# A change to a kernel

A Trainium2 kernel in Tile for eight cores. Each change is traced through the code before it is run; then its result is given, and at the end why.

## The inputs

From the reference program:

~~~python
kernel_name = 'mk_adaln_d1_jaxref_r8_4522d5'
~~~

The reference program's inputs, by name, type and shape, before any split over the cores:

~~~text
L0_attn_x: bfloat16 [4, 512, 128]
L0_attn_Wq: bfloat16 [128, 128]
L0_attn_bq: bfloat16 [128]
L0_attn_Wk: bfloat16 [128, 128]
L0_attn_bk: bfloat16 [128]
L0_attn_Wv: bfloat16 [128, 128]
L0_attn_bv: bfloat16 [128]
L0_attn_Wo: bfloat16 [128, 128]
L0_attn_bo: bfloat16 [128]
L0_attn_gamma: bfloat16 [128]
L0_attn_beta: bfloat16 [128]
L0_ffn_gate_w: bfloat16 [128, 8]
L0_ffn_gate_b: bfloat16 [8]
L0_ffn_w1: bfloat16 [8, 128, 512]
L0_ffn_b1: bfloat16 [8, 512]
L0_ffn_w2: bfloat16 [8, 512, 128]
L0_ffn_b2: bfloat16 [8, 128]
L0_ffn_ln_g: bfloat16 [128]
L0_ffn_ln_b: bfloat16 [128]
L0_c: bfloat16 [4, 128]
L0_wmod: bfloat16 [128, 768]
~~~

## The kernel

This version passes the check below.

~~~python
import numpy as np
import ml_dtypes
from concourse import mybir
import concourse.bass as bass
import concourse.tile as tile
F = mybir.ActivationFunctionType
A = mybir.AluOpType
ET = mybir.EngineType
BF = mybir.dt.bfloat16
F32 = mybir.dt.float32
GROUPS = [list(range(8))]
EPS = 1e-5
TEMP = 0.9
SCALE = 1.0 / float(np.sqrt(8.0))
NEG = -1.0e37
def input_shard_spec():
    return {
        "L0_attn_x": (("core_a", "core_b"), None, None),
        "L0_c": (("core_a", "core_b"), None),
    }
def _consts():
    p = np.arange(128)
    ident = np.eye(128)
    ones_v = np.zeros((128, 4, 32))
    for v in range(4):
        ones_v[:, v, 8 * v : 8 * v + 8] = 1.0
    qmask = np.zeros((128, 4))
    for v in range(4):
        qmask[:, v] = (p // 8) % 4 == v
    ind = np.zeros((128, 4, 128))
    for c in range(4):
        ind[c, c] = ind[32 + c, c] = 1.0
    return np.concatenate([ident, qmask, ones_v.reshape(128, 128), ind.reshape(128, 512)], axis=1)
def _masks():
    p = np.arange(128)
    kc, kp = p // 64, p % 64
    q = np.arange(64)
    return np.stack([np.where(2 * kp[:, None] + kc[:, None] <= 2 * q[None, :] + par, 0.0, NEG) for par in range(2)])
def kernel(tc, ins, outs):
    nc = tc.nc
    x, out = ins["L0_attn_x"], outs[0]
    w1, w2 = ins["L0_ffn_w1"], ins["L0_ffn_w2"]
    P = 128
    cst_np = _consts().astype(ml_dtypes.bfloat16)
    NCST = cst_np.shape[1]
    cst_d = nc.inline_tensor(cst_np, name="cst")
    msk_d = nc.inline_tensor(_masks().astype(ml_dtypes.bfloat16), name="msk")
    idf_d = nc.inline_tensor(np.eye(128, dtype=np.float32), name="idf")
    with (
        tc.sbuf_pool(name="c", bufs=1) as cp,
        tc.sbuf_pool(name="wk", bufs=2) as wk,
        tc.sbuf_pool(name="big", bufs=3) as bp,
        tc.psum_pool(name="ps", bufs=1) as pp,
        tc.manual_schedule(engines={ET.PE, ET.Activation, ET.DVE, ET.Pool, ET.SP}),
    ):
        spare = []
        def ps_S():
            if spare:
                spare.append(spare.pop(0))
                return spare[-1]
            return pp.tile([P, 1024], F32, name="S", tag="S", bufs=2)
        def ps_m(shape, dt=F32, name="m"):
            return pp.tile(shape, dt, name=name, tag="m", bufs=2)
        held = []
        def ps_acc(i):
            return held[i] if held else pp.tile([P, 512], F32, name="po", tag=("O", "Sm")[i], bufs=1)
        def sb(shape, dt, name):
            return cp.tile(shape, dt, name=name)
        fin = [sb([P, 128], BF, f"fin{t}") for t in range(2)]
        every = [sb([P, 8, 128], BF, f"every{t}") for t in range(2)]
        xa = sb([P, 2, 256], BF, "xa")
        cst = sb([P, NCST], BF, "cst")
        ccol = sb([P, 1], BF, "ccol")
        bq = sb([P, 1], F32, "bq")
        mask = sb([P, 64], BF, "mask")
        wq, wkk, wv, wo = (sb([P, 128], BF, n) for n in ("wq", "wkk", "wv", "wo"))
        wmod = sb([P, 768], BF, "wmod")
        bv = sb([P, 128], BF, "bv")
        rows = sb([P, 4, 128], BF, "rows")
        bo = sb([1, 128], BF, "bo")
        gwf = sb([P, 8], F32, "gwf")
        gbr = sb([P, 8], F32, "gbr")
        b1t = sb([36, 4, 128], BF, "b1t")
        b2 = sb([8, 128], BF, "b2")
        w1s = sb([P, 8, 512], BF, "w1s")
        w2s = sb([P, 8, 4, 128], BF, "w2s")
        idf = sb([P, 128], F32, "idf")
        xo = sb([P, 2, 128], BF, "xo")
        def rowb(name):
            return ins[name][:].partition_broadcast(P)
        def colv(ap):
            return ap.rearrange("(p o) -> p o", o=1)
        nc.scalar.preload_act_table_set("natural_log_exp_and_others")
        nc.sync.dma_start(out=xa[:], in_=x[0].rearrange("(h p c) d -> p h (c d)", h=2, c=2))
        nc.scalar.dma_start(out=ccol[:], in_=colv(ins["L0_c"][0, :]))
        nc.scalar.dma_start(out=wmod[:], in_=ins["L0_wmod"][:, :])
        nc.scalar.dma_start(out=cst[:, 0:260], in_=cst_d[:, 0:260])
        pid_sp = nc.sync.partition_id()
        par_sp = pid_sp % 2
        nc.sync.dma_start(out=mask[:].unsqueeze(1), in_=msk_d.rearrange("r k q -> k r q")[:, bass.ds(par_sp, 1), :])
        nc.gpsimd.dma_start(out=wkk[:], in_=ins["L0_attn_Wk"][:, :])
        nc.gpsimd.dma_start(out=wq[:], in_=ins["L0_attn_Wq"][:, :])
        nc.gpsimd.dma_start(out=bq[:], in_=colv(ins["L0_attn_bq"][:]))
        nc.gpsimd.dma_start(out=wv[:], in_=ins["L0_attn_Wv"][:, :])
        nc.gpsimd.dma_start(out=bv[:], in_=rowb("L0_attn_bv"))
        nc.sync.dma_start(out=rows[:, 0, :], in_=rowb("L0_attn_gamma"))
        nc.sync.dma_start(out=rows[:, 1, :], in_=rowb("L0_attn_beta"))
        xv = x[0].rearrange("(t p r) d -> p t r d", t=2, r=2)
        nc.sync.dma_start(out=xo[:].unsqueeze(2), in_=xv[:, :, bass.ds(par_sp, 1), :])
        nc.sync.dma_start(out=wo[:], in_=ins["L0_attn_Wo"][:, :])
        nc.sync.dma_start(out=bo[:], in_=ins["L0_attn_bo"][:].rearrange("(o d) -> o d", o=1))
        nc.sync.dma_start(out=w1s[:], in_=w1[:, :, :].rearrange("e d f -> d e f"))
        nc.sync.dma_start(out=cst[0:36, 260:], in_=cst_d[0:36, 260:])
        b1v = ins["L0_ffn_b1"][:, :].rearrange("(g h) (c p) -> h c g p", h=2, c=4)
        for hh in range(2):
            nc.sync.dma_start(out=b1t[32 * hh : 32 * hh + 4], in_=b1v[hh])
        nc.sync.dma_start(out=idf[:], in_=idf_d[:, :])
        nc.sync.dma_start(out=b2[:], in_=ins["L0_ffn_b2"][:, :])
        nc.gpsimd.dma_start(out=gwf[:], in_=ins["L0_ffn_gate_w"][:, :])
        nc.gpsimd.dma_start(out=gbr[:], in_=rowb("L0_ffn_gate_b"))
        nc.sync.dma_start(out=rows[:, 2, :], in_=rowb("L0_ffn_ln_g"))
        nc.sync.dma_start(out=rows[:, 3, :], in_=rowb("L0_ffn_ln_b"))
        nc.sync.dma_start(out=w2s[:], in_=w2[:, :, :].rearrange("e (c p) d -> p e c d", c=4))
        ident = cst[:, 0:128]
        qmask = cst[:, 128:132]
        onesv = cst[:, 132:260].rearrange("p (v m) -> p v m", v=4)
        ind = cst[:, 260:772]
        dz = sb([P, 512], BF, "dz")
        nc.vector.memset(dz[:], 0.0)
        epst = sb([P, 1], F32, "epst")
        nc.vector.memset(epst[:], EPS)
        vz = sb([P, 4, 544], BF, "vz")
        nc.vector.memset(vz[:], 0.0)
        onec = sb([P, 1], BF, "onec")
        nc.vector.memset(onec[:], 1.0)
        sel = sb([P, 16, 128], F32, "sel")
        ones = sb([1, 128], BF, "ones")
        nc.vector.memset(ones[:], 1.0)
        zt = [sb([P, 128], BF, f"zt{t}") for t in range(2)]
        mhalf = sb([P, 2], F32, "mhalf")
        nc.vector.memset(mhalf[:], -0.5)
        warm = pp.tile([P, 512], F32, name="warm", tag="O", bufs=1)
        def dummy(n):
            for _ in range(n):
                nc.tensor.matmul(warm[:], dz[:, 0:128], dz[:], start=True, stop=True)
        pid_pe = nc.tensor.partition_id()
        par_pe = pid_pe % 2
        dummy(6)
        def ln_stats(src, n, tag):
            st = wk.tile([P, n, 6], F32, name="st" + tag)
            for i in range(n):
                nc.vector.bn_stats(st[:, i, :], src(i))
            return st
        def ln_aggr(st, n, tag):
            mv = wk.tile([P, n, 2], F32, name="mv" + tag)
            for i in range(n):
                nc.vector.bn_aggr(mv[:, i, :], st[:, i, :])
            return mv
        def ln_rows(src, n, tag):
            return ln_aggr(ln_stats(src, n, tag), n, tag)
        def rstd_act(mv, n, tag):
            ln = wk.tile([P, n], F32, name="ln" + tag)
            rs = wk.tile([P, n], F32, name="rs" + tag)
            nc.scalar.activation(ln[:], mv[:, :, 1], F.Ln, bias=epst[:])
            nc.scalar.activation(rs[:], ln[:], F.Exp, scale=-0.5)
            return rs
        def rstd_pool(mv, n, tag):
            rs = wk.tile([P, n], F32, name="rs" + tag)
            ve = wk.tile([P, n], F32, name="ve" + tag)
            nc.vector.tensor_scalar(ve[:], mv[:, :, 1], EPS, None, op0=A.add)
            nc.gpsimd.tensor_tensor(rs[:], ve[:], mhalf[:, 0:n], op=A.pow)
            return rs
        hT = sb([P, 2, 2, 2, 64], BF, "hT")
        kT = sb([P, 2, 2, 128], BF, "kT")
        qT = sb([P, 4, 2, 128], BF, "qT")
        cf = sb([P, 4], F32, "cf")
        silu = sb([P, 1], BF, "silu")
        modc = sb([P, 4], F32, "modc")
        pm = ps_m([P, 4], name="pm")
        sa, ca1, sbc, cb1 = (modc[:, i : i + 1] for i in range(4))
        def xrow(h):
            return lambda i: xa[:, h, 128 * i : 128 * i + 128]
        def z_op(z, h, mv, rs):
            for i in range(2):
                nc.vector.tensor_scalar(z[:, i, :], xrow(h)(i), mv[:, i, 0:1], rs[:, i : i + 1], op0=A.subtract, op1=A.mult)
        nc.scalar.activation(cf[:, 0:1], ccol[:], F.Exp, scale=-1.0)
        mv0 = ln_rows(xrow(0), 2, "a0")
        nc.vector.tensor_scalar(cf[:, 1:2], cf[:, 0:1], 1.0, None, op0=A.add)
        rs0 = rstd_act(mv0, 2, "a0")
        nc.vector.reciprocal(cf[:, 2:3], cf[:, 1:2])
        nc.vector.tensor_tensor(silu[:], ccol[:], cf[:, 2:3], op=A.mult)
        for i, ch in enumerate((0, 1, 3, 4)):
            nc.tensor.matmul(pm[:, i : i + 1], wmod[:, 128 * ch : 128 * ch + 128], silu[:], start=True, stop=True)
        z0 = wk.tile([P, 2, 128], BF, name="z")
        z_op(z0, 0, mv0, rs0)
        nc.vector.tensor_copy(modc[:, 0::2], pm[:, 0::2])
        nc.vector.tensor_scalar(modc[:, 1::2], pm[:, 1::2], 1.0, None, op0=A.add)
        def h_half(h, z):
            pt = ps_m([P, 2, 128], BF, name="pt")
            for i in range(2):
                nc.tensor.transpose(pt[:, i, :], z[:, i, :], ident)
            nc.vector.tensor_scalar(
                hT[:, h].rearrange("d j c i -> d c j i"), pt[:].rearrange("d c (j i) -> d c j i", j=2), ca1, sa, op0=A.mult, op1=A.add
            )
        def fill(ap, k, start=True):
            for i in range(k):
                nc.tensor.matmul(ap, dz[:, 0:128], dz[:, 0 : ap.shape[-1]], start=start and i == 0, stop=True, skip_group_check=True)
        pk1 = []
        def k_half(h, eng, k=0):
            pk = ps_m([P, 256], name="pk")
            fill(pk[:], k)
            nc.tensor.matmul(pk[:], wkk[:], hT[:, h].rearrange("d j c i -> d (j c i)"), start=True, stop=True)
            if eng is None:
                pk1.append(pk)
            elif eng == "act":
                nc.scalar.activation(kT[:, h].rearrange("d c p -> d (c p)"), pk[:], F.Copy)
            else:
                nc.vector.tensor_copy(kT[:, h].rearrange("d c p -> d (c p)"), pk[:])
        def q_half(h):
            pq = ps_m([P, 128], name="pq")
            hv = hT[:, h].rearrange("d j c i -> d j (c i)")
            nc.tensor.matmul(pq[:].rearrange("e (j i) -> e j i", j=2), wq[:], hv[:, :, bass.ds(par_pe * 64, 64)], start=True, stop=True)
            nc.vector.scalar_tensor_tensor(
                qT[:, :, h, :],
                pq[:].unsqueeze(1).to_broadcast([P, 4, 128]),
                bq[:],
                qmask.unsqueeze(2).to_broadcast([P, 4, 128]),
                op0=A.add,
                op1=A.mult,
            )
        def v_half(h):
            pv = ps_m([P, 2, 128], name="pv")
            for i in range(2):
                nc.tensor.matmul(pv[:, i, :], hT[:, h, i].rearrange("d c i -> d (c i)"), wv[:], start=True, stop=True)
            for i in range(2):
                dst = vz[:, 2 * h + i, :].rearrange("p (v x) -> p v x", x=136)[:, :, 0:128].rearrange("p v (g m) -> p v g m", g=4)[:, :, :, 0:8]
                nc.vector.tensor_tensor(
                    dst,
                    pv[:, i, :].rearrange("p (g v d) -> p v g d", g=4, v=4),
                    bv[:].rearrange("p (g v d) -> p v g d", g=4, v=4),
                    op=A.add,
                )
        vzm = vz[:, :, 0:512].rearrange("p j (v g m) -> p j v g m", v=4, g=4)
        st1 = wk.tile([P, 2, 6], F32, name="sta1")
        nc.vector.bn_stats(st1[:, 0, :], xrow(1)(0))
        h_half(0, z0)
        dummy(1)
        nc.vector.bn_stats(st1[:, 1, :], xrow(1)(1))
        mv1 = ln_aggr(st1, 2, "a1")
        k_half(0, "act")
        q_half(0)
        steps = [(t, j, gp) for t in range(2) for j in range(2 + 2 * t) for gp in range(2)]
        S_of, P_of, O_of = {}, {}, {}
        def width(t, j):
            return 64 if j == 2 * t + 1 else 128
        def alloc_S(n):
            t, j, gp = steps[n]
            w = width(t, j)
            diag = j >= 2 * t
            S = ps_S()
            if w == 128:
                Sv = S[:].rearrange("k (g v q) -> k g v q", g=2, v=4)
            else:
                Sv = S[:].rearrange("k (g x) -> k g x", g=2)[:, :, 0:256].rearrange("k g (v q) -> k g v q", v=4)
            if diag:
                for g2 in range(2):
                    nc.tensor.matmul(
                        Sv[:, g2, :, 0:64], ident, mask[:].unsqueeze(1).to_broadcast([P, 4, 64]), start=True, stop=False, skip_group_check=True
                    )
            S_of[n] = Sv
        def emit_S(n):
            t, j, gp = steps[n]
            w = width(t, j)
            q0 = 128 - w
            diag = j >= 2 * t
            if n not in S_of:
                alloc_S(n)
            Sv = S_of[n]
            for g2 in range(2):
                g = 2 * gp + g2
                lh = kT[32 * g : 32 * g + 32, j // 2, j % 2, :]
                nc.tensor.matmul(Sv[:, g2], lh, qT[32 * g : 32 * g + 32, :, t, q0:], start=not diag, stop=True, skip_group_check=True)
        def emit_exp(n):
            t, j, gp = steps[n]
            w = width(t, j)
            pT = bp.tile([P, 2, 4, w], BF, name="pT", tag=f"pT{w}", bufs=6)
            nc.scalar.activation(pT[:], S_of.pop(n), F.Exp, scale=SCALE)
            P_of[n] = pT
        def emit_PV(t, j, n, vs=range(4)):
            w = width(t, j)
            q0 = 128 - w
            if j == 0 and 0 in vs:
                O_of[t] = (ps_acc(0), ps_acc(1))
            po, psm = O_of[t]
            pts = [P_of[n - 1], P_of[n]]
            last = j == 2 * t + 1
            for v in vs:
                st = j == 0 and v == 0
                en = last and v == 3
                for g in range(4):
                    nc.tensor.matmul(
                        po[32 * g : 32 * g + 32, q0:128], vzm[:, j, v, g, :], pts[g // 2][:, g % 2, v, :], start=st, stop=en, skip_group_check=True
                    )
                for g in range(4):
                    nc.tensor.matmul(
                        psm[32 * g : 32 * g + 32, q0:128], onesv[:, v, :], pts[g // 2][:, g % 2, v, :], start=st, stop=en, skip_group_check=True
                    )
        G1 = sb([P, 128], F32, "G1")
        B1 = sb([P, 128], F32, "B1")
        G3 = sb([P, 128], F32, "G3")
        B3 = sb([P, 128], F32, "B3")
        xb = sb([P, 2, 128], F32, "xb")
        x1 = sb([P, 2, 128], F32, "x1")
        x1b = sb([P, 2, 128], F32, "x1b")
        pg = sb([P, 2, 8], F32, "pg")
        pgT = sb([8, 2, 128], BF, "pgT")
        acc = [sb([P, 128], F32, f"acc{t}") for t in range(2)]
        accb = [sb([P, 128], F32, f"accb{t}") for t in range(2)]
        sg = sb([P, 2, 128], F32, "sg")
        gg = sb([P, 2, 128], F32, "gg")
        gr = sb([P, 2, 128], F32, "gr")
        silub = sb([P, 128], BF, "silub")
        silo = sb([P, 128], BF, "silo")
        def mod_rows_a():
            nc.gpsimd.tensor_tensor(cf[:, 3:4], ccol[:], cf[:, 2:3], op=A.mult)
            nc.gpsimd.tensor_copy(silub[:], cf[:, 3:4].to_broadcast([P, 128]))
            nc.gpsimd.tensor_tensor(silo[:], cf[:, 3:4].to_broadcast([P, 128]), silub[:], op=A.subtract)
        def mod_rows_b():
            pr = ps_m([P, 2, 128], name="pr")
            for i, ch in enumerate((2, 5)):
                nc.tensor.matmul(pr[:, i, :], silub[:], wmod[:, 128 * ch : 128 * ch + 128], start=True, stop=False)
                nc.tensor.matmul(pr[:, i, :], silo[:], wmod[:, 128 * ch : 128 * ch + 128], start=False, stop=True)
            nc.vector.tensor_copy(gr[:], pr[:])
        def clamp_lo(i):
            g, s_, o = gr[:, i, :], sg[:, i, :], gg[:, i, :]
            nc.gpsimd.tensor_scalar(s_, g, 0.0, 0.5, op0=A.is_ge, op1=A.subtract)
            nc.gpsimd.tensor_tensor(o, g, s_, op=A.mult)
        def clamp_hi(i):
            s_, o = sg[:, i, :], gg[:, i, :]
            nc.gpsimd.tensor_scalar(o, o, 0.125, 4.0, op0=A.max, op1=A.mult)
            nc.gpsimd.tensor_tensor(o, o, s_, op=A.mult)
        def mod_rows_c():
            clamp_lo(0)
            clamp_hi(0)
            nc.gpsimd.tensor_tensor(G1[:], gg[:, 0, :], rows[:, 0, :], op=A.mult)
            nc.gpsimd.tensor_tensor(B1[:], gg[:, 0, :], rows[:, 1, :], op=A.mult)
            for t in range(2):
                nc.gpsimd.tensor_tensor(xb[:, t, :], xo[:, t, :], B1[:], op=A.add)
        def mod_rows_d():
            nc.gpsimd.tensor_tensor(G3[:], gg[:, 1, :], rows[:, 2, :], op=A.mult)
            nc.gpsimd.tensor_tensor(B3[:], gg[:, 1, :], rows[:, 3, :], op=A.mult)
        rr = [sb([P, 128], F32, f"rr{t}") for t in range(2)]
        py_of, oT_of = {}, {}
        def norm(t, first=False):
            po, psm = O_of[t]
            oT_of[t] = wk.tile([P, 128], BF, name="oT")
            if t == 0:
                po_s, sm_s = wk.tile([P, 128], F32, name="po_s"), wk.tile([P, 128], F32, name="sm_s")
                nc.vector.tensor_copy(sm_s[:], psm[:, 0:128])
                nc.vector.tensor_copy(po_s[:], po[:, 0:128])
                if first:
                    nc.vector.tensor_copy(kT[:, 1].rearrange("d c p -> d (c p)"), pk1[0][:])
                nc.vector.reciprocal(rr[t][:], sm_s[:])
                po = po_s
            else:
                lns = wk.tile([P, 128], F32, name="lns")
                nc.scalar.activation(lns[:], psm[:, 0:128], F.Ln)
                nc.scalar.activation(rr[t][:], lns[:], F.Exp, scale=-1.0)
            nc.vector.tensor_tensor(oT_of[t][:], po[:, 0:128], rr[t][:], op=A.mult)
        lgs = [sb([P, 8], F32, f"lg{t}") for t in range(2)]
        nbs = [sb([P, 1], F32, f"nb{t}") for t in range(2)]
        def post(t, first=False):
            norm(t, first)
            yield
            py = ps_m([P, 128], name="py")
            nc.tensor.matmul(py[:], ones[:], bo[:], start=True, stop=False)
            nc.tensor.matmul(py[:], oT_of[t][:], wo[:], start=False, stop=True)
            yield
            mv = ln_rows(lambda i: py[:], 1, "y")
            rs = rstd_pool(mv, 1, "y")
            ty = wk.tile([P, 128], F32, name="ty")
            nc.vector.scalar_tensor_tensor(ty[:], py[:], mv[:, 0, 0:1], G1[:], op0=A.subtract, op1=A.mult)
            yield
            nc.vector.scalar_tensor_tensor(x1[:, t, :], ty[:], rs[:], xb[:, t, :], op0=A.mult, op1=A.add)
            mv = ln_rows(lambda i: x1[:, t, :], 1, "x")
            rs = rstd_pool(mv, 1, "x")
            yield
            z2 = wk.tile([P, 128], F32, name="z2")
            nc.vector.tensor_scalar(z2[:], x1[:, t, :], mv[:, 0, 0:1], rs[:], op0=A.subtract, op1=A.mult)
            yield
            pz = ps_m([P, 128], name="pz")
            nc.tensor.transpose(pz[:], z2[:], idf[:])
            yield
            nc.vector.tensor_scalar(zt[t][:], pz[:], cb1, sbc, op0=A.mult, op1=A.add)
            h2 = wk.tile([P, 128], F32, name="h2")
            nc.vector.tensor_scalar(h2[:], pz[:], cb1, sbc, op0=A.mult, op1=A.add)
            yield
            pl = ps_m([P, 8], name="pl")
            nc.tensor.matmul(pl[:], h2[:], gwf[:], start=True, stop=True)
            yield
            lg, nb = lgs[t], nbs[t]
            nc.vector.tensor_tensor(lg[:], pl[:], gbr[:], op=A.add)
            top = wk.tile([P, 8], F32, name="top")
            nc.vector.max(top[:], lg[:])
            th = wk.tile([P, 8], F32, name="th")
            nc.vector.tensor_scalar(nb[:], top[:, 0:1], top[:, 1:2], -0.5 / TEMP, op0=A.add, op1=A.mult)
            yield
            nc.scalar.activation(th[:], lg[:], F.Tanh, bias=nb[:], scale=1.0 / TEMP)
            yield
            nc.vector.tensor_scalar(th[:], th[:], 0.5, 0.5, op0=A.mult, op1=A.add)
            nc.vector.scalar_tensor_tensor(pg[:, t, :], lg[:], top[:, 1:2], th[:], op0=A.is_ge, op1=A.mult)
            yield
            ppg = ps_m([8, 128], name="ppg")
            nc.tensor.transpose(ppg[:], pg[:, t, :], idf[:])
            nc.vector.tensor_copy(pgT[:, t, :], ppg[:])
            pb = ps_m([P, 128], name="pb")
            nc.tensor.matmul(pb[:], pgT[:, t, :], b2[:], start=True, stop=True)
            yield
            nc.vector.tensor_tensor(acc[t][:], pb[:], acc[t][:], op=A.add)
        H_of, G_of, Y_of, T_of, A_of = {}, {}, {}, {}, {}
        def bias(t, ep):
            S = ps_S()
            Sv = S[:].rearrange("f (e c q) -> f e c q", e=2, c=4)
            for e2 in range(2):
                r0 = 32 * e2
                nc.tensor.matmul(
                    Sv[:, e2].rearrange("f c q -> f (c q)"), b1t[r0 : r0 + 4, ep, :], ind[r0 : r0 + 4, :], start=True, stop=False, skip_group_check=True
                )
            H_of[t, ep] = Sv
            T_of[t, ep] = S
        def main(t, ep):
            Sv = H_of[t, ep]
            for e2 in range(2):
                e = 2 * ep + e2
                for c in range(4):
                    nc.tensor.matmul(
                        Sv[:, e2, c, :], w1s[:, e, 128 * c : 128 * c + 128], zt[t][:], start=False, stop=True, skip_group_check=True
                    )
        def ffn1(t, ep):
            bias(t, ep)
            main(t, ep)
        def gelu(t, ep):
            G = bp.tile([P, 2, 4, 128], BF, name="G", tag="G", bufs=8)
            Sv = H_of.pop((t, ep))
            if (t, ep) == (1, 3):
                for e2 in range(2):
                    nc.scalar.activation(G[:, e2], Sv[:, e2], F.Gelu)
            else:
                nc.scalar.activation(G[:], Sv, F.Gelu)
            G_of[t, ep] = G
        def ffn2(t, ep):
            G = G_of.pop((t, ep))
            pfa = ps_acc(ep % 2)
            pf = pfa[:, 0:256].rearrange("p (e d) -> p e d", e=2)
            A_of[ep % 2] = pfa
            for e2 in range(2):
                e = 2 * ep + e2
                for c in range(4):
                    nc.tensor.matmul(pf[:, e2, :], G[:, e2, c, :], w2s[:, e, c, :], start=c == 0, stop=c == 3)
            Y_of[t, ep] = pf
        def combine(t, ep):
            pf = Y_of.pop((t, ep))
            for e2 in range(2):
                e = 2 * ep + e2
                o = accb[t] if e in (1, 3, 5) else acc[t]
                if ep == 0:
                    nc.vector.tensor_scalar(o[:], pf[:, e2, :], pg[:, t, e : e + 1], None, op0=A.mult)
                else:
                    nc.vector.scalar_tensor_tensor(o[:], pf[:, e2, :], pg[:, t, e : e + 1], o[:], op0=A.mult, op1=A.add)
        def merge(t):
            nc.vector.tensor_tensor(acc[t][:], accb[t][:], acc[t][:], op=A.add)
        fin_of = {}
        def finish_a(t):
            mv = ln_rows(lambda i: acc[t][:], 1, "f")
            rs = rstd_pool(mv, 1, "f")
            tf = wk.tile([P, 128], F32, name="tf")
            nc.vector.scalar_tensor_tensor(tf[:], acc[t][:], mv[:, 0, 0:1], G3[:], op0=A.subtract, op1=A.mult)
            fin_of[t] = (tf, rs)
        def finish_b(t):
            tf, rs = fin_of.pop(t)
            nc.vector.scalar_tensor_tensor(fin[t][:], tf[:], rs[:], x1b[:, t, :], op0=A.mult, op1=A.add)
        def finish(t):
            finish_a(t)
            finish_b(t)
        ov = out[:, :, :].rearrange("b (t p r) d -> t p b (r d)", t=2, r=2)
        def gather(t):
            with tc.collective(replica_groups=GROUPS, shared_outs=[every[t][:]], sems=1, stream=t) as cc:
                cc.remote_dma_broadcast_einops(every[t][:], fin[t][:], remote_sem=cc.sems[0], repeat="R p f -> S p R f")
                cc.wait_inc(cc.sems[0], 16, acquire=[every[t][:]])
            nc.sync.dma_start(out=ov[t], in_=every[t][:].rearrange("p (b r) d -> p b (r d)", b=4))
        okt = [sb([P, 2, 128], BF, f"ok{t}") for t in range(2)]
        flag = sb([1, 1], mybir.dt.int32, "flag")
        def check_rows(t, c0=0, c1=128):
            nc.gpsimd.tensor_scalar(okt[t][:, 0, c0:c1], rr[t][:, c0:c1], 1e-30, None, op0=A.is_ge)
            nc.gpsimd.tensor_scalar(okt[t][:, 1, c0:c1], rr[t][:, c0:c1], 1e30, None, op0=A.is_le)
        def check_sum():
            pc = ps_m([1, 128], name="pc")
            for i in range(4):
                nc.tensor.matmul(pc[:], onec[:], okt[i // 2][:, i % 2, :], start=i == 0, stop=i == 3)
            yield
            nc.vector.tensor_reduce(flag[:], pc[:], axis=mybir.AxisListType.X, op=A.min)
        def exact_attention(t):
            mx = cp.tile([P, 16], F32, name="mx", tag="mx", bufs=1)
            nc.vector.memset(mx[:], NEG)
            own = [n for n in range(len(steps)) if steps[n][0] == t]
            for n in own:
                _, j, gp = steps[n]
                w = width(t, j)
                emit_S(n)
                Sv = S_of.pop(n)
                sc = cp.tile([P, 2, 4, 128], F32, name="sc", tag="sc", bufs=1)
                if w < 128:
                    nc.vector.memset(sc[:], NEG)
                nc.vector.tensor_copy(sc[:, :, :, 128 - w :], Sv)
                for g2 in range(2):
                    pq = ps_m([P, 4, 128], name="pq")
                    for v in range(4):
                        nc.tensor.transpose(pq[:, v, :], sc[:, g2, v, :], idf[:])
                    m4 = wk.tile([P, 4], F32, name="m4")
                    nc.vector.tensor_reduce(m4[:], pq[:], axis=mybir.AxisListType.X, op=A.max)
                    mh = mx[:, 8 * gp + 4 * g2 : 8 * gp + 4 * g2 + 4]
                    nc.vector.tensor_tensor(mh, mh, m4[:], op=A.max)
            nc.vector.tensor_scalar(mx[:], mx[:], -1.0, None, op0=A.mult)
            pq = ps_m([16, 128], name="pq")
            nc.tensor.transpose(pq[:], mx[:], idf[:])
            mxT = cp.tile([P, 128], F32, name="mxT", tag="mxT", bufs=1)
            nc.vector.memset(mxT[:], 0.0)
            nc.vector.tensor_copy(mxT[0:16, :], pq[:])
            for n in own:
                _, j, gp = steps[n]
                q0 = 128 - width(t, j)
                emit_S(n)
                for i in range(8):
                    h = 8 * gp + i
                    nc.tensor.matmul(
                        S_of[n][:, i // 4, i % 4, :], sel[:, h, :], mxT[:, q0:], start=False, stop=True, skip_group_check=True
                    )
                emit_exp(n)
                if gp == 1:
                    emit_PV(t, j, n)
        gens = {}
        def adv(t, k=1):
            if t not in gens:
                gens[t] = post(t)
            for _ in range(k):
                next(gens[t], None)
        def x1b_op(t):
            nc.gpsimd.tensor_tensor(x1b[:, t, :], x1[:, t, :], B3[:], op=A.add)
        ve1 = wk.tile([P, 2], F32, name="ve1")
        rs1 = wk.tile([P, 2], F32, name="rs1")
        nc.gpsimd.tensor_scalar(ve1[:], mv1[:, :, 1], EPS, None, op0=A.add)
        nc.gpsimd.tensor_tensor(rs1[:], ve1[:], mhalf[:], op=A.pow)
        mod_rows_a()
        alloc_S(0)
        v_half(0)
        emit_S(0)
        alloc_S(1)
        emit_S(1)
        z1 = wk.tile([P, 2, 128], BF, name="z")
        z_op(z1, 1, mv1, rs1)
        h_half(1, z1)
        def step(n):
            emit_exp(n)
            if n + 2 < len(steps):
                emit_S(n + 2)
        def more(k):
            pw = ps_m([P, 512], name="pw")
            fill(pw[:], k)
        dummy(1)
        emit_exp(0)
        emit_S(2)
        q_half(1)
        mod_rows_b()
        step(1)
        step(2)
        emit_PV(0, 0, 1)
        mod_rows_c()
        step(3)
        emit_PV(0, 1, 3)
        k_half(1, None)
        step(4)
        gens[0] = post(0, True)
        adv(0)
        v_half(1)
        step(5)
        emit_PV(1, 0, 5)
        step(6)
        clamp_lo(1)
        adv(0)
        adv(0)
        clamp_hi(1)
        step(7)
        emit_PV(1, 1, 7)
        adv(0)
        mod_rows_d()
        step(8)
        adv(0)
        step(9)
        emit_PV(1, 2, 9)
        emit_exp(10)
        adv(0)
        adv(0)
        check_rows(0)
        emit_exp(11)
        emit_PV(1, 3, 11)
        adv(1)
        nc.scalar.preload_act_table_set("gelu_and_others")
        bias(0, 0)
        main(0, 0)
        check_rows(1)
        adv(1)
        adv(0)
        gelu(0, 0)
        bias(0, 1)
        main(0, 1)
        adv(1)
        adv(0)
        adv(0)
        gelu(0, 1)
        cs = check_sum()
        next(cs)
        more(1)
        x1b_op(0)
        bias(0, 2)
        main(0, 2)
        adv(1)
        adv(0)
        next(cs, None)
        gelu(0, 2)
        adv(1)
        bias(0, 3)
        main(0, 3)
        adv(1)
        gelu(0, 3)
        adv(1)
        bias(1, 0)
        flag_v = nc.values_load(flag[0:1, 0:1], engines=(ET.PE, ET.Activation, ET.DVE, ET.Pool, ET.SP), min_val=0, max_val=512)
        spare.extend([T_of[0, 3], T_of[1, 0]])
        held.extend([ps_acc(0), ps_acc(1)])
        def ffn_tail(fast):
            gelu(1, 0)
            adv(1)
            bias(1, 1)
            main(1, 1)
            adv(1)
            adv(1)
            gelu(1, 1)
            if fast:
                ffn2(0, 0)
                adv(0)
                combine(0, 0)
                ffn2(0, 1)
                combine(0, 1)
            adv(1)
            bias(1, 2)
            main(1, 2)
            gelu(1, 2)
            if fast:
                adv(0)
                ffn2(0, 2)
                combine(0, 2)
                merge(0)
                ffn2(0, 3)
                combine(0, 3)
                finish_a(0)
            x1b_op(1)
            bias(1, 3)
            main(1, 3)
            gelu(1, 3)
            adv(1)
            ffn2(1, 0)
            combine(1, 0)
            if fast:
                finish_b(0)
            adv(1)
            ffn2(1, 1)
            combine(1, 1)
            ffn2(1, 2)
            combine(1, 2)
            merge(1)
            ffn2(1, 3)
        with tc.If(flag_v >= 512, preferred_fallthrough_block=True) as cmp:
            main(1, 0)
            ffn_tail(True)
        with cmp.Else():
            nc.scalar.preload_act_table_set("natural_log_exp_and_others")
            nc.vector.memset(sel[:], 0.0)
            for h in range(16):
                nc.vector.tensor_copy(sel[0:16, h, :], idf[0:16, h : h + 1].to_broadcast([16, 128]))
            for t in range(2):
                exact_attention(t)
                gens[t] = post(t)
                adv(t, 7)
                x1b_op(t)
                if t == 0:
                    nc.scalar.preload_act_table_set("gelu_and_others")
                    adv(0, 4)
                    for ep in range(4):
                        ffn1(0, ep)
                        gelu(0, ep)
                        ffn2(0, ep)
                        combine(0, ep)
                        if ep == 2:
                            merge(0)
                    adv(0, 9)
                    finish(0)
                    nc.scalar.preload_act_table_set("natural_log_exp_and_others")
            nc.scalar.preload_act_table_set("gelu_and_others")
            ffn1(1, 0)
            ffn_tail(False)
        gather(0)
        combine(1, 3)
        finish(1)
        gather(1)
~~~

## The check

Each version is built for the chip and then run in the instruction-level simulator with its race detector on. The run must end, and the outputs must be finite and agree with the reference within bounds. A version can fail by a data race, a semaphore race, a deadlock, NaN or inf, wrong values, a read of memory that it has not written, or a refusal by the build. The simulator fills memory that was never written with NaN and refuses most reads of bytes that still belong to an earlier tile. Tile gives a tile its slot at its first write; tiles of one tag take their slots in the order in which the code first writes them, while other ready work may be reordered; a deadlock over slots is found when the kernel is built. The race detector takes semaphore waits and drains, with what follows from them, as order. Queue order serves between TensorE's matmuls and transposes, except in the row-tile case below; on another engine it does not order a compute instruction's write after an earlier compute instruction's read, whatever the distance. It also counts as data races, when nothing orders them, two engines on one PSUM bank and 32-partition quadrant, reads included; two matmuls from different row tiles of one tiling mode into one bank and quadrant; and two Pool instructions in which different Q7 cores both read or both write the same 16 partitions, the cores being counted from each operand's start partition. A wait on an engine's compute instruction covers its earlier compute instructions. Most reads of SBUF or PSUM bytes last written under another tensor's name are refused, padding included.

## Change 1, to the kernel above

~~~diff
--- before.py
+++ after.py
@@ -1,3 +1,4 @@
+from itertools import count
 import numpy as np
 import ml_dtypes
 from concourse import mybir
@@ -29,7 +30,7 @@
         qmask[:, v] = (p // 8) % 4 == v
     ind = np.zeros((128, 4, 128))
     for c in range(4):
-        ind[c, c] = ind[32 + c, c] = 1.0
+        ind[c::32, c] = 1.0
     return np.concatenate([ident, qmask, ones_v.reshape(128, 128), ind.reshape(128, 512)], axis=1)
 def _masks():
     p = np.arange(128)
@@ -59,11 +60,12 @@
                 spare.append(spare.pop(0))
                 return spare[-1]
             return pp.tile([P, 1024], F32, name="S", tag="S", bufs=2)
+        turn = count()
         def ps_m(shape, dt=F32, name="m"):
-            return pp.tile(shape, dt, name=name, tag="m", bufs=2)
+            return pp.tile(shape, dt, name=name, tag="ma" if held or next(turn) % 2 else "mb", bufs=1)
         held = []
         def ps_acc(i):
-            return held[i] if held else pp.tile([P, 512], F32, name="po", tag=("O", "Sm")[i], bufs=1)
+            return held[i % len(held)] if held else pp.tile([P, 512], F32, name="po", tag=("O", "Sm")[i], bufs=1)
         def sb(shape, dt, name):
             return cp.tile(shape, dt, name=name)
         fin = [sb([P, 128], BF, f"fin{t}") for t in range(2)]
@@ -80,7 +82,7 @@
         bo = sb([1, 128], BF, "bo")
         gwf = sb([P, 8], F32, "gwf")
         gbr = sb([P, 8], F32, "gbr")
-        b1t = sb([36, 4, 128], BF, "b1t")
+        b1t = sb([100, 2, 128], BF, "b1t")
         b2 = sb([8, 128], BF, "b2")
         w1s = sb([P, 8, 512], BF, "w1s")
         w2s = sb([P, 8, 4, 128], BF, "w2s")
@@ -110,9 +112,9 @@
         nc.sync.dma_start(out=wo[:], in_=ins["L0_attn_Wo"][:, :])
         nc.sync.dma_start(out=bo[:], in_=ins["L0_attn_bo"][:].rearrange("(o d) -> o d", o=1))
         nc.sync.dma_start(out=w1s[:], in_=w1[:, :, :].rearrange("e d f -> d e f"))
-        nc.sync.dma_start(out=cst[0:36, 260:], in_=cst_d[0:36, 260:])
-        b1v = ins["L0_ffn_b1"][:, :].rearrange("(g h) (c p) -> h c g p", h=2, c=4)
-        for hh in range(2):
+        nc.sync.dma_start(out=cst[0:100, 260:], in_=cst_d[0:100, 260:])
+        b1v = ins["L0_ffn_b1"][:, :].rearrange("(g h) (c p) -> h c g p", h=4, c=4)
+        for hh in range(4):
             nc.sync.dma_start(out=b1t[32 * hh : 32 * hh + 4], in_=b1v[hh])
         nc.sync.dma_start(out=idf[:], in_=idf_d[:, :])
         nc.sync.dma_start(out=b2[:], in_=ins["L0_ffn_b2"][:, :])
@@ -422,9 +424,9 @@
             S = ps_S()
             Sv = S[:].rearrange("f (e c q) -> f e c q", e=2, c=4)
             for e2 in range(2):
-                r0 = 32 * e2
+                r0 = 32 * (2 * (ep % 2) + e2)
                 nc.tensor.matmul(
-                    Sv[:, e2].rearrange("f c q -> f (c q)"), b1t[r0 : r0 + 4, ep, :], ind[r0 : r0 + 4, :], start=True, stop=False, skip_group_check=True
+                    Sv[:, e2].rearrange("f c q -> f (c q)"), b1t[r0 : r0 + 4, ep // 2, :], ind[r0 : r0 + 4, :], start=True, stop=False, skip_group_check=True
                 )
             H_of[t, ep] = Sv
             T_of[t, ep] = S
@@ -450,7 +452,7 @@
             G_of[t, ep] = G
         def ffn2(t, ep):
             G = G_of.pop((t, ep))
-            pfa = ps_acc(ep % 2)
+            pfa = ps_acc(next(bank) if held else ep % 2)
             pf = pfa[:, 0:256].rearrange("p (e d) -> p e d", e=2)
             A_of[ep % 2] = pfa
             for e2 in range(2):
@@ -469,6 +471,7 @@
                     nc.vector.scalar_tensor_tensor(o[:], pf[:, e2, :], pg[:, t, e : e + 1], o[:], op0=A.mult, op1=A.add)
         def merge(t):
             nc.vector.tensor_tensor(acc[t][:], accb[t][:], acc[t][:], op=A.add)
+        bank = count()
         fin_of = {}
         def finish_a(t):
             mv = ln_rows(lambda i: acc[t][:], 1, "f")
@@ -606,12 +609,12 @@
         adv(1)
         nc.scalar.preload_act_table_set("gelu_and_others")
         bias(0, 0)
+        bias(0, 1)
         main(0, 0)
         check_rows(1)
         adv(1)
         adv(0)
         gelu(0, 0)
-        bias(0, 1)
         main(0, 1)
         adv(1)
         adv(0)
@@ -619,8 +622,9 @@
         gelu(0, 1)
         cs = check_sum()
         next(cs)
+        x1b_op(0)
         more(1)
-        x1b_op(0)
+        ffn2(0, 0)
         bias(0, 2)
         main(0, 2)
         adv(1)
@@ -629,45 +633,44 @@
         gelu(0, 2)
         adv(1)
         bias(0, 3)
+        adv(1)
         main(0, 3)
-        adv(1)
         gelu(0, 3)
         adv(1)
+        combine(0, 0)
         bias(1, 0)
         flag_v = nc.values_load(flag[0:1, 0:1], engines=(ET.PE, ET.Activation, ET.DVE, ET.Pool, ET.SP), min_val=0, max_val=512)
         spare.extend([T_of[0, 3], T_of[1, 0]])
-        held.extend([ps_acc(0), ps_acc(1)])
+        held.extend([ps_acc(1), pp.tile([P, 512], F32, name="pfm", tag="mb", bufs=1), A_of[0]])
         def ffn_tail(fast):
             gelu(1, 0)
             adv(1)
+            if fast:
+                adv(0)
             bias(1, 1)
             main(1, 1)
             adv(1)
             adv(1)
             gelu(1, 1)
             if fast:
-                ffn2(0, 0)
+                ffn2(0, 1)
                 adv(0)
-                combine(0, 0)
-                ffn2(0, 1)
                 combine(0, 1)
             adv(1)
             bias(1, 2)
             main(1, 2)
             gelu(1, 2)
             if fast:
-                adv(0)
                 ffn2(0, 2)
                 combine(0, 2)
                 merge(0)
                 ffn2(0, 3)
                 combine(0, 3)
                 finish_a(0)
-            x1b_op(1)
             bias(1, 3)
             main(1, 3)
+            x1b_op(1)
             gelu(1, 3)
-            adv(1)
             ffn2(1, 0)
             combine(1, 0)
             if fast:
@@ -676,6 +679,7 @@
             ffn2(1, 1)
             combine(1, 1)
             ffn2(1, 2)
+            adv(1)
             combine(1, 2)
             merge(1)
             ffn2(1, 3)
~~~

### Trace

1. The hunks, in order.
 - `from itertools import count`: a Python counter.
 - `ind[c::32, c] = 1.0`: constant rows c, c+32, c+64, c+96.
 - `ps_m`: tag `m` with two slots becomes `ma` and `mb` with one each, alternating by `turn`; once `held` is filled, always `ma`. `ps_acc` indexes `held[i % len(held)]`.
 - `b1t` becomes [100, 2, 128]; `cst[0:100, 260:]` is loaded; four b1 loads at rows 0, 32, 64, 96.
 - `bias`: `r0 = 32 * (2 * (ep % 2) + e2)`, index `ep // 2`.
 - `ffn2`: bank from `next(bank)` once held; `bank = count()`.
 - Main sequence: `bias(0, 1)` earlier; `x1b_op(0)` before `more(1)`; `ffn2(0, 0)` and `combine(0, 0)` before the If; one `adv(1)` before `main(0, 3)`.
 - `held` gets three tiles: a new `Sm` tile, `pfm` in `mb`, and `A_of[0]`.
 - `ffn_tail`: an early `adv(0)`, `ffn2(0, 0)` gone, later `adv(0)` gone, `x1b_op(1)` and an `adv(1)` moved.

2. Bias data. `"(g h) (c p) -> h c g p", h=4` gives e = 4g + h. `bias` reads h = 2(ep%2)+e2 and g = ep//2, so e = 4(ep//2)+2(ep%2)+e2 = 2ep+e2. For ep=3, e2=1: rows 96 to 99, g=1, e=7. Each load fills a [4, 2, 128] block. The selector rows 96 to 99 carry ones and lie inside `cst_d[0:100, 260:]`. Unloaded rows such as 4 to 31 are never operands. This closes.

3. Row tiles. Do four row groups now meet in one bank? `Sv[:, e2]` is 4*128 fp32 = 2 KiB, one bank per e2. `bias(0, 0)` uses rows 0 and 32 in its two banks, `bias(0, 1)` rows 64 and 96 in the other S tile. On the fast path, reuse of a `bias` call's S tile follows its gelu. No two row tiles are in flight in one bank.

4. S slots. `bias(0, 1)` now precedes `main(0, 0)`, so both S slots are occupied. Their former tiles are those of steps 10 and 11, whose last readers `emit_exp(10)` and `emit_exp(11)` come earlier in the code. This closes.

5. PSUM space: S takes 2*2 banks, `ma`, `mb`, `O` and `Sm` one each, 8 in all. `pfm` shares `mb`. It fits.

6. Turns before `held`: pm 0 (`mb`), pt 1 (`ma`), pk 2, pq 3, pv 4, pt 5, pq 6, pr 7, pk 8, pv 9, py(0) 10, pz(0) 11, py(1) 12, pl(0) 13, pc 14, pw 15, pz(1) 16. Does any tile outlive its successor in the same tag? pk 8 is read in `norm(0, True)` before py 10 is written. py 12 is read at stage 3 of post(1), before pc 14. pl 13 is read at stage 9 of post(0), before pw 15. pc 14 is read by the second `next(cs, None)`, before pz 16. pz 16 is read by stage 7 of post(1), before `pfm`. All close.

7. Stages of `post`: 1 norm, 2 py, 3 ty, 4 x1, 5 z2, 6 pz, 7 zt/h2, 8 pl, 9 lg/top/nb, 10 tanh, 11 pg, 12 ppg/pgT/pb, 13 acc. Counting the `adv` calls up to `flag_v`: post(0) has run 1 (after `k_half(1, None)`), 2, 3, 4, 5, 6, 7, 8, 9, 10, 11; post(1) has run 1 to 7. `combine(0, 0)` therefore follows `pg` of t=0, and stage 13 of post(0) will follow `combine(0, 0)`. The moved work has its inputs.

8. Fast tail, with `held` filled so every `ps_m` is `ma`, one slot. `adv(1)` runs stage 8 of post(1): `pl = ps_m([P, 8], name="pl")` and its matmul, then yields. The new `adv(0)` runs stage 12 of post(0): `ppg = ps_m([8, 128], name="ppg")`, `nc.tensor.transpose(ppg[:], ...)`, `nc.vector.tensor_copy(pgT[:, t, :], ppg[:])`, then pb.
 Is `pl` free when ppg is first written? Its only reader is `nc.vector.tensor_tensor(lg[:], pl[:], gbr[:], op=A.add)`, stage 9 of post(1), reached by the `adv(1)` after `main(1, 1)`.
 The chain: the ppg transpose on PE waits for the `ma` slot, hence for the lg add on VectorE. The lg add stands behind the pgT copy on VectorE, and the pgT copy reads ppg. The cycle is ppg transpose, lg add, pgT copy, ppg transpose.

9. Could the scheduler lift the lg add over the pgT copy? Its inputs are ready, so a free scheduler could. But the kernel opens `tc.manual_schedule(engines={ET.PE, ET.Activation, ET.DVE, ET.Pool, ET.SP})`, naming DVE and PE, and the code places single VectorE lines by hand, as with the `pk1[0]` copy inside `norm`. Read that way, VectorE keeps code order, and the Trainium skill gives VectorE's queue as strict FIFO. The cycle then stands. With the two-slot tag `m`, ppg would have taken the other slot; in the earlier order stage 9 also came before stage 12.

10. Remaining tail: pb of post(0) is read at stage 13, before ppg of post(1). `combine(1, 3)` follows stage 13 of post(1), which needs `combine(1, 0)`, present. `x1b_op(1)` precedes `finish(1)`. These close.

11. Banks after the If. In the fast branch `ffn2` is called for (0,1), (0,2), (0,3), (1,0), (1,1), (1,2), (1,3): counts 0 to 6, so (1,3) goes to `held[0]`. The Else branch is traced next from count 7: four calls for t=0 take 7 to 10, then (1,0) to (1,3) take 11 to 14, so its (1,3) goes to `held[2]`, as 14 % 3 = 2. `Y_of[1, 3]` is overwritten in Python by the Else trace. `combine(1, 3)` after the If thus reads `held[2]`, which in the fast run holds `ffn2(1, 2)`, experts 4 and 5, weighted with the gates of 6 and 7. That is finite and wrong on the fast path. The passing code used `ep % 2`, index 1 in both branches.

12. Else branch slots: `exact_attention` uses `held[0]` and `held[1]`, two different banks. Its `pq` tiles are written and read in turn, so one `ma` slot is enough there. No earlier failure.

13. Ranking: the slot cycle of step 8 is met at build, before any value exists; it rests on VectorE keeping code order under `manual_schedule`. The bank mismatch of step 11 holds under any schedule but shows only at the output comparison. The forecast is a deadlock over the single `ma` slot found at build, with wrong values as the alternative should the lg add be reordered.

Verdict before the run: it deadlocks (chance of passing: 3 in 100).

### Result

The version deadlocked.

~~~text
concourse.bass_interp.DeadlockException: Deadlock detected!
Tile ppg_774 (needed by I-775, InstMatmult from kernel.py::416) is waiting for a slot of tag 'ma' of pool 'ps' (bufs=1); all of that tag's slots are held by pl_772.
If the tiles on a line above must be live at the same time, raise bufs= for their tag or give some of them another tag.
Core 0, ins I-776, InstTensorCopy from kernel.py::417 deadlocked waiting for instruction I-775, InstMatmult from kernel.py::416 to complete in instruction I-776
Core 0, ins I-778, InstMatmult from kernel.py::419 deadlocked waiting for instruction I-776, InstTensorCopy from kernel.py::417 to complete in instruction I-778
Core 0, ins I-778, InstMatmult from kernel.py::419 deadlocked waiting for instruction I-775, InstMatmult from kernel.py::416 to start in instruction I-778
Core 0, ins I-779, InstMatmult from kernel.py::428 deadlocked waiting for instruction I-778, InstMatmult from kernel.py::419 to start in instruction I-779
Core 0, ins I-780, InstMatmult from kernel.py::428 deadlocked waiting for instruction I-779, InstMatmult from kernel.py::428 to start in instruction I-780
Core 0, ins I-781, InstMatmult from kernel.py::438 deadlocked waiting for instruction I-779, InstMatmult from kernel.py::428 to start in instruction I-781
Core 0, ins I-781, InstMatmult from kernel.py::438 deadlocked waiting for instruction I-780, InstMatmult from kernel.py::428 to start in instruction I-781
Core 0, ins I-782, InstMatmult from kernel.py::438 deadlocked waiting for instruction I-781, InstMatmult from concourse/kernel
~~~

## Trying a fix

Step 8 found it: ppg_774, written by I-775, waits for tag `ma`, held by pl_772; copy I-776 waits for I-775. Stage 9 of post(1) must precede stage 12 of post(0). Step 11's unequal bank counts need one index per (t, ep) in both arms; the cut message cannot show them.

~~~diff
--- before.py
+++ after.py
@@ -453,5 +453,5 @@
         def ffn2(t, ep):
             G = G_of.pop((t, ep))
-            pfa = ps_acc(next(bank) if held else ep % 2)
+            pfa = ps_acc(4 * t + ep - 1 if held else ep % 2)
             pf = pfa[:, 0:256].rearrange("p (e d) -> p e d", e=2)
             A_of[ep % 2] = pfa
@@ -472,5 +472,4 @@
         def merge(t):
             nc.vector.tensor_tensor(acc[t][:], accb[t][:], acc[t][:], op=A.add)
-        bank = count()
         fin_of = {}
         def finish_a(t):
@@ -646,6 +645,4 @@
             gelu(1, 0)
             adv(1)
-            if fast:
-                adv(0)
             bias(1, 1)
             main(1, 1)
@@ -654,4 +651,5 @@
             gelu(1, 1)
             if fast:
+                adv(0)
                 ffn2(0, 1)
                 adv(0)
~~~

The lg add now frees pl before ppg; pb is then read by stage 13 before post(1) takes `ma` again. The new index gives 0, 1, 2, 0, 1, 2, 0 in the fast arm and ends at 0 in both arms. PSUM stays at 8 banks. The remaining risk is a fault past the deadlock, above all in the new row groups or the held tiles across the arms; the recount found none. Chance of passing: 88 in 100.

The patched version passed the check.

The run confirms that the patched version builds and gives correct outputs in the simulator; it was not run on a chip. The patch cures the slot cycle. It gives up the early place of stage 12 of `post(0)`, ahead of `bias(1, 1)`, and replaces the running `bank` counter with an index from `t` and `ep`. That second mend leaves the banks of the fast arm as the counter gave them, so the move of `adv(0)` is what removes the cycle. It was not run alone, so the run does not prove its need.

## Why change 1 failed

The first of two rules decides the reported deadlock; the second concerns only the fault of step 11. A one-slot tag must be released before its next tile's first write, so the last read of the old tile must not stand behind work that needs the new one; this comes from the message and the check. A tile read after the If must be the same one in both arms; this comes from the trace order in Python.

The first kernel had `bufs=2` for `m`, stage 12 after the `lg` add, and `ep % 2` as the bank index.

On a chip. The build stops while the instructions are being ordered, so no program exists and nothing reaches a chip.

The trace in hindsight. The forecast was right, and step 8 decided it. Step 9 rested on a reading of `manual_schedule`, whose code is not printed; the deadlock fits that reading.

Step 6's turns recount to 0 to 16, and step 7's stages to 11 and 7.

Step 11's second fault recounts as well: 6 against 14, so `held[0]` against `held[2]`. It was never run by itself. The patched version lacks it: `4 * t + ep - 1` gives 6 for t=1, ep=3, so `held[0]` in both arms.

To carry over. When a two-slot tag is cut to one slot and generator stages are moved, check at each interleaving that the last reader of the tile holding the slot neither depends on the next tile's first write nor stands, on its in-order engine, behind anything that depends on that write.
